# A change to a kernel

A Trainium2 kernel in raw Bass. Each change is traced through the code before it is run; then its result is given, and at the end why.

## The inputs

From the reference program:

~~~python
kernel_name = 'mk_perceiver_d1_seqx_r4_0eb1a5'
~~~

The reference program's inputs, by name, type and shape:

~~~text
x: float32 [1, 256, 256]
ctx_2048: float32 [1, 4096, 512]
mask_BxS2_if0: int32 [1, 4096]
L0_xattn_W_in: float32 [256, 256]
L0_xattn_b_in: float32 [256]
L0_xattn_g_res: float32 [256]
L0_xattn_g_init: float32 [512]
L0_attn_ln1_g: float32 [256]
L0_attn_ln1_b: float32 [256]
L0_attn_ln2_g: float32 [256]
L0_attn_ln2_b: float32 [256]
L0_attn_rms_in_w: float32 [256]
L0_attn_Wq: float32 [256, 256]
L0_attn_Wk: float32 [256, 256]
L0_attn_Wv: float32 [256, 512]
L0_attn_conv_q_w: float32 [256, 4]
L0_attn_conv_k_w: float32 [256, 4]
L0_attn_conv_v_w: float32 [512, 4]
L0_attn_Wa: float32 [256, 4]
L0_attn_dt_bias: float32 [4]
L0_attn_A_log: float32 [4]
L0_attn_Wb: float32 [256, 4]
L0_attn_Wg: float32 [256, 512]
L0_attn_o_norm_w: float32 [128]
L0_attn_Wo: float32 [512, 256]
L0_attn_W2: float32 [256, 256]
L0_attn_b2: float32 [256]
L0_ffn_Wr: float32 [256, 8]
L0_ffn_Wi: float32 [8, 256, 256]
L0_ffn_Wo: float32 [8, 256, 256]
~~~

## The kernel

This version passes the check below. Parts that the changes do not touch are left out, as marked.

~~~python
import concourse.bass as bass
from concourse import mybir
from contextlib import ExitStack
import numpy as np
T, D, P = 256, 256, 128
H, KD, VD, TAPS = 4, 64, 128, 4
E, LENS, CTXD = 8, 4096, 512
NBLK = T // P
LCOL = LENS // P
LN_EPS, RMS_EPS, QK_EPS = 1e-5, 1e-5, 1e-6
QC, KC, VC, GC, ABC, WCOLS = 0, 256, 512, 1024, 1536, 1544
LEVELS = (2, 4, 8, 16, 32)
ATANH = (1 / 15, 1 / 13, 1 / 11, 1 / 9, 1 / 7, 1 / 5, 1 / 3)
CONST = {}
_at = 0
for _name, _width in (("reset", 3 * LCOL), ("tri_lt", P), ("ident", P), ("iota16", 16), ("scol", 2),
                      ("mask_d", 16), ("mask_lt", 16), ("earlier", E * E), ("headones", 2),
                      ("decay", 3 * P), ("tri_le", P), ("tri_gt", P),
                      ("levels", 64 * (1 + len(LEVELS))), ("ident64", 64)):
    CONST[_name] = (_at, _at + _width)
    _at += _width
NFIRST = CONST["decay"][0]
NCONST = _at
G_RES, RMS_W, O_W, CONV, NCOLS = 0, 2, 4, 5, 5 + 8 * TAPS
R_GINIT, R_BIN, R_LN1G, R_LN1B, R_LN2G, R_LN2B, R_DTB, R_ALOG, NROWS = 0, 256, 512, 768, 1024, 1280, 1536, 1540, 1544
def shape_constants():
    c = np.zeros((P, NCONST), np.float32)
    def put(name, a):
        c[:a.shape[0], CONST[name][0]:CONST[name][1]] = a
# ... lines 30 to 37 left out
    L = np.where(lag >= 0, b * a ** np.maximum(lag, 0), 0.0)
# ... lines 39 to 41 left out
    for m in (1,) + LEVELS:
        up = (j[:, None] // m + 1 == j[None] // m) & (j[:, None] // m % 2 == 0)
        masks.append(np.tile(-up.astype(np.float32), (2, 1)))
    put("levels", np.concatenate(masks, 1))
    put("ident64", np.tile(np.eye(64), (2, 1)))
    put("headones", i[:, None] // KD == np.arange(2)[None])
    put("scol", i[:, None] + 1 + P * np.arange(2)[None])
    put("iota16", np.tile(np.arange(16), (P, 1)))
    put("earlier", np.tile((np.arange(E)[None] < np.arange(E)[:, None]).reshape(-1), (P, 1)))
    put("mask_d", np.eye(16))
    put("mask_lt", np.arange(16)[:, None] < np.arange(16)[None])
    put("reset", np.tile((np.arange(3 * LCOL) % LCOL != 0), (P, 1)))
    return c
def program(nc, A_x, A_ctx, A_lens, A_consts, A_cols, A_rows, A_b2, A_win, A_wcat, A_wo, A_w2, A_wr, A_wit, A_fwo, out):
    f32, f32r, bf16, i32 = mybir.dt.float32, mybir.dt.float32r, mybir.dt.bfloat16, mybir.dt.int32
    ALU, ACT, AX = mybir.AluOpType, mybir.ActivationFunctionType, mybir.AxisListType
    ctx = ExitStack()
    with ctx:
        def sb(name, shape, dt=f32):
            return ctx.enter_context(nc.sbuf_tensor(name, shape, dt))
        def sem(name):
            return ctx.enter_context(nc.semaphore(name))
        def sb_twice(name, later, shape, later_dt):
            with nc.sbuf_tensor(name, shape, f32) as first:
                pass
            return first, sb(later, shape, later_dt)
# ... lines 68 to 84 left out
        def C(name, parts=P):
            return consts[0:parts, CONST[name][0]:CONST[name][1]]
        ident = C("ident")
        def level_mask(i, r=slice(0, P)):
            at = CONST["levels"][0] + 64 * i
            return consts[r, at:at + 64].unsqueeze(1).broadcast_to([r.stop - r.start, H, 64])
# ... lines 91 to 162 left out
        AT2 = sb("AT2", [P, H, P])
        PT1 = sb("PT1", [P, H, T])
        PT2 = sb("PT2", [P, H, P])
        Ats = sb("Ats", [P, NBLK, H, P])
        X = sb("X", [P, NBLK, H, 64])
        XT = sb("XT", [P, NBLK, H, 64])
        U = sb("U", [P, NBLK, H, 64])
        U128 = sb("U128", [64, NBLK, H, 64])
        XTF = sb("XTF", [P, NBLK, H, P])
        vp = sb("vp", [P, NBLK, H, VD])
        F = sb("F", [P, NBLK, H, VD])
# ... lines 174 to 210 left out
        before = sb("before", [P, NBLK, E, E])
# ... lines 212 to 215 left out
        B = [ctx.enter_context(nc.psum_tensor(f"B{i}", [P, 512], f32)) for i in range(8)]
        names = """ld_x ld_ctx ld_lens ld_consts ld_cols ld_rows ld_b2 ld_win ld_wcat ld_wo ld_w2 ld_wr st_out
            ones_set eps_set var_a xn_ready cs_ready limbs_summed onehots_ready bounds_ready onehot_t dep_ready
            xb_ready x1_copied y_ready z0_ready var_1 z_ready hh_ready xT0 xT1 hT0 hT1 ctx_ss sd_ctx sd_a sd_b sd_z z_ss x_turned dep_done
            limb_offsets bound_counts cum_rows x1_done hh_turned ab_done gate_done ea_ready exp_a expA_ready
            decay_mm decay_exp masked_e ksq_ready kse_ready ksr_ready qsq_ready kk_done at_ready a_turned ats_ready
            x_base0 x_base1 xt_base0 xt_base1 u_done u_ready x_done x_ready xt_ready xt64_done xt64_ready u128_done u128_ready
            xt128_done xt128_ready xtf_diag v_turned vp_ready qk_done pt_ready qe_ready f_done r_done r_ready
            o_done osq_ready oms_ready sd_o og_ready og_turned ogt_ready enc_done base_ready var_2 sd_2 h2_ready
            h2_turned h2t0 h2t1 w2_done gelu_ready x2_ready var_3 rs_3 x3_ready x3_turned x3t0 x3t1 logits_done
            lsh_ready pe_ready moe_done moe_used wp_split wr_split x3_lo wp_done wp_ready dve_step pool_step conv_pool conv_q
            f_ready0 f_ready1 g_masked0 g_masked1 g_ready gate_mm k0_done k1_done kss_done ld_first pool_set
            q0_done q1_done qss_done silu_k silu_q silu_v v01_done v23_done v_copied tap_last0 tap_last1 tap_last2
            tap_last3 conv_k""".split()
        S = {n: sem(n) for n in names}
# ... lines 231 to 237 left out
        EARLY = 3
        wp_bank = (B[6], B[7], B[6], B[5], B[4], B[6], B[4], B[5])
        UB, XB = (B[1], B[6]), (B[7], B[0])
# ... lines 241 to 243 left out
        v_bank = (B[4], B[5])
        f_bank = ((B[7], B[0]), (B[1], B[6]))
        r_bank = (B[1], B[6])
        o_bank = ((B[2], B[3]), (B[4], B[5]))
        turn_bank = (B[7], B[0])
        sum_bank = (B[1], B[6])
# ... lines 250 to 270 left out
        def _(pool):
            n = [0]
            def link(ins):
                ins.then_inc(S["pool_step"], 1)
                n[0] += 1
                pool.wait_ge(S["pool_step"], n[0])
# ... lines 277 to 285 left out
            def split(hi, lo, of):
                link(pool.tensor_scalar(hi, of, 1.0, 0.0, ALU.mult, ALU.add))
                return pool.tensor_tensor(lo, of, hi.bitcast(f32), ALU.subtract)
            def split_wp(e):
                pool.wait_ge(S["wp_ready"], e + 1)
                split(wphi[:, e], wplo[:, e], wp[:, :, e]).then_inc(S["wp_split"], 1)
            pool.wait_ge(S["ld_x"], 16)
# ... lines 293 to 304 left out
            def convolve(tile, i):
                for lag in range(TAPS):
                    c = CONV + TAPS * tile + TAPS - 1 - lag
                    o = cv[:, tile] if lag == 0 else vtap[:, lag - 1, lag:T]
                    mul = pool.tensor_scalar(o, vraw[:, i, 0:T - lag], cols[:, c:c + 1], 0.0, ALU.mult, ALU.add)
                    link(mul)
                    if lag == 0:
                        continue
                    add = pool.tensor_tensor(cv[:, tile, lag:T], cv[:, tile, lag:T], o, ALU.add)
                    if lag < TAPS - 1:
                        link(add)
                add.then_inc(S["conv_pool"], 1)
# ... lines 317 to 320 left out
            pool.tensor_tensor(XT[:, 0], U[:, 0], C("ident64").unsqueeze(1).broadcast_to([P, H, 64]), ALU.add)\
                .then_inc(S["xt_base0"], 1)
            pool.wait_ge(S["v_copied"], 1)
            convolve(6, 0)
            pool.wait_ge(S["conv_pool"], 1)
# ... lines 326 to 328 left out
            for b in range(NBLK):
                pool.wait_ge(S["at_ready"], 4 * (b + 1))
                e = E1[:, :, 0:P] if b == 0 else E2[:]
                pool.tensor_tensor(e, e, C("tri_le").unsqueeze(1).broadcast_to([P, H, P]), ALU.mult)\
                    .then_inc(S["masked_e"], 1)
            pool.wait_ge(S["v_copied"], 2)
            pool.wait_ge(S["conv_pool"], 2)
            convolve(4, 0)
# ... lines 337 to 349 left out
        def _(act):
# ... lines 351 to 356 left out
            act.dma_start(b2row[:], A_b2).then_inc(S["ld_b2"], 16)
            def evac_wp(e):
                act.wait_ge(S["wp_done"], e + 1)
                act.activation(wp[:, :, e], wp_bank[e][:].rearrange("p (m d) -> p m d", m=2), ACT.Copy)\
                    .then_inc(S["wp_ready"], 1)
            act.wait_ge(S["var_a"], 1)
            act.activation(sd[:], mv[:, :, 1], ACT.Sqrt, scale=1.0 + RMS_EPS, bias=eps[:, 1:2]).then_inc(S["sd_a"], 1)
# ... lines 364 to 369 left out
            act.wait_ge(S["ld_cols"], 16)
            act.activation(xT[:, 1], B[1][:, 0:T], ACT.Copy, scale=cols[:, G_RES + 1:G_RES + 2]).then_inc(S["xT1"], 1)
            act.wait_ge(S["var_1"], 1)
            act.activation(sd1[:, 0], mv1[:, :, 1], ACT.Sqrt, bias=eps[:, 0:1]).then_inc(S["sd_b"], 1)
            act.activation(sd1[:, 1], mv1[:, :, 1], ACT.Sqrt, scale=1.0 + LN_EPS, bias=eps[:, 1:2]).then_inc(S["sd_b"], 1)
            evac_wp(0)
            for b in range(NBLK):
                act.wait_ge(S["z_ready"], b + 1)
# ... lines 378 to 381 left out
            for b in range(NBLK):
                act.wait_ge(S["z0_ready"], b + 1)
                act.activation(x1[:, b], B[3 + b][:, 0:D], ACT.Copy).then_inc(S["x1_copied"], 1)
            act.wait_ge(S["hh_turned"], 2)
            act.activation(hT[:, 1], B[1][:, 0:T], ACT.Copy, scale=cols[:, RMS_W + 1:RMS_W + 2]).then_inc(S["hT1"], 1)
            evac_wp(1)
            evac_wp(2)
            act.wait_ge(S["ld_rows"], 16)
            act.activation(expA[:], rows[:, R_ALOG:R_ALOG + H], ACT.Exp).then_inc(S["expA_ready"], 1)
            def last_tap(tile, done):
                act.wait_ge(S[done], 1)
                at = tile_at.get(tile, 0)
                act.activation(cv[:, tile], tile_bank[tile][:, at:at + T], ACT.Copy,
                               scale=cols[:, CONV + TAPS * tile + 3:CONV + TAPS * tile + 4]).then_inc(S[f"tap_last{tile}"], 1)
            def silu(tile, conv, done):
                act.wait_ge(S[conv[0]], conv[1])
                act.activation(sv[:, tile], cv[:, tile], ACT.Silu).then_inc(S[done], 1)
            act.wait_ge(S["ea_ready"], 1)
            act.activation(ex[:], ea[:], ACT.Exp).then_inc(S["exp_a"], 1)
            last_tap(2, "k0_done")
            last_tap(3, "k1_done")
            def silu_gate(b):
                act.wait_ge(S["gate_mm"], b + 1)
                act.activation(sg[:, b].rearrange("p h v -> p (h v)"), gate_bank[b][:], ACT.Silu)\
                    .then_inc(S["gate_done"], 1)
            def copy_v(i, done):
                act.wait_ge(S[done], 1)
                if i == 1:
                    act.wait_ge(S["conv_pool"], 2)
                act.activation(vraw[:].rearrange("p i t -> p (i t)"), B[4][:], ACT.Copy)\
                    .then_inc(S["v_copied"], 1)
            silu_gate(0)
            silu(2, ("conv_k", 1), "silu_k")
            silu(3, ("conv_k", 2), "silu_k")
            silu_gate(1)
            def decay(i, o):
                act.wait_ge(S["decay_mm"], i + 1)
                act.activation(o, decay_bank[i][:].rearrange("p (h t) -> p h t", h=H), ACT.Exp)\
                    .then_inc(S["decay_exp"], 1)
            decay(0, E1[:, :, 0:P])
            decay(1, E2[:])
            copy_v(0, "v23_done")
            for b in range(NBLK):
                act.wait_ge(S["a_turned"], b + 1)
                act.activation(Ats[:, b].rearrange("p h t -> p (h t)"), XB[b][:], ACT.Copy).then_inc(S["ats_ready"], 1)
                if b == 0:
                    decay(2, E1[:, :, P:T])
            last_tap(0, "q0_done")
            for level in range(len(LEVELS)):
                for b in range(NBLK):
                    act.wait_ge(S["x_done"], 2 * level + b + 1)
                    if level == len(LEVELS) - 1:
                        act.wait_ge(S["xt64_done"], b + 1)
                    act.activation(X[:, b].rearrange("p h t -> p (h t)"), XB[b][:, 0:256], ACT.Copy)\
                        .then_inc(S["x_ready"], 1)
                if level == 0:
                    last_tap(1, "q1_done")
                if level == 1:
                    act.activation(warm[:], eps[:, 0:1], ACT.Silu)
                    copy_v(1, "v01_done")
                if level == 2:
                    silu(0, ("conv_q", 1), "silu_q")
                    silu(1, ("conv_q", 2), "silu_q")
                    evac_wp(3)
                if level == 3:
                    evac_wp(4)
                    silu(4, ("conv_pool", 3), "silu_v")
                    silu(5, ("conv_pool", 4), "silu_v")
                    silu(6, ("conv_pool", 1), "silu_v")
                    silu(7, ("conv_pool", 2), "silu_v")
            act.wait_ge(S["pool_set"], 2)
            for b in range(NBLK):
                act.wait_ge(S["xt64_ready"], b + 1)
                for i in range(2):
                    r = slice(64 * i, 64 * i + 64)
                    ins = act.activation(XTF[r, b, :, r], XT[r, b], ACT.Copy)
                ins.then_inc(S["xtf_diag"], 1)
            def square_o(b):
                for p_ in range(2):
                    act.wait_ge(S["o_done"], 2 * b + p_ + 1)
                    act.activation(osq[:, b, 2 * p_:2 * p_ + 2].rearrange("p h v -> p (h v)"),
                                   o_bank[b][p_][:, 0:256], ACT.Square).then_inc(S["osq_ready"], 1)
            for b in range(NBLK):
                act.wait_ge(S["f_done"], 2 * b + 1)
                act.activation(F[:, b, 0:2].rearrange("p h v -> p (h v)"), f_bank[b][0][:, 0:256], ACT.Copy)\
                    .then_inc(S["f_ready0"], 1)
                if b == 0:
                    act.activation(warm[:], eps[:, 0:1], ACT.Sqrt)
                    square_o(0)
            for b in range(NBLK):
                if b == 1:
                    square_o(1)
                act.wait_ge(S["oms_ready"], b + 1)
                act.activation(osd[:, b], omv[:, b], ACT.Sqrt).then_inc(S["sd_o"], 1)
            evac_wp(5)
            for b in range(NBLK):
                act.wait_ge(S["og_turned"], b + 1)
                act.activation(ogT[:, b].rearrange("p h t -> p (h t)"), turn_bank[b][:], ACT.Copy,
                               scale=cols[:, O_W:O_W + 1]).then_inc(S["ogt_ready"], 1)
            for b in range(NBLK):
                act.wait_ge(S["var_2"], b + 1)
                act.activation(sd2[:, b:b + 1], mv2[:, b, 1:2], ACT.Sqrt, bias=eps[:, 0:1]).then_inc(S["sd_2"], 1)
            act.activation(warm[:], eps[:, 0:1], ACT.Gelu)
            act.wait_ge(S["h2_turned"], 2)
            act.activation(h2T[:, 1], turn_bank[1][:, 0:T], ACT.Copy).then_inc(S["h2t1"], 1)
            for b in range(NBLK):
                act.wait_ge(S["w2_done"], b + 1)
                act.activation(ge[:, b], sum_bank[b][:, 0:D], ACT.Gelu).then_inc(S["gelu_ready"], 1)
            act.activation(warm[:], eps[:, 0:1], ACT.Exp)
            evac_wp(6)
            evac_wp(7)
            act.wait_ge(S["x3_turned"], 2)
            act.activation(x3hi[:, 1], turn_bank[1][:, 0:T], ACT.Copy).then_inc(S["x3t1"], 1)
            act.wait_ge(S["lsh_ready"], 1)
            act.activation(pe_[:], lsh[:], ACT.Exp).then_inc(S["pe_ready"], 1)
        @block.tensor
        def _(pe):
            mm = pe.matmul
            def turn(src, banks, ready, done):
                for k in range(2):
                    for b in range(NBLK):
                        if k == 0:
                            pe.wait_ge(S[ready], b + 1)
                        ins = pe.transpose(banks[k][:, b * P:(b + 1) * P], src[:, b, k * P:(k + 1) * P], ident)
                    ins.then_inc(S[done], 1)
            def moe_product(e, halves=(0, 1)):
                pe.wait_ge(ld_moe[e // 2], 32)
                if e == 2:
                    pe.wait_ge(S["wp_ready"], 1)
                for m in halves:
                    for k in range(2):
                        ins = mm(wp_bank[e][:, m * D:(m + 1) * D], wit[:, e, k, m * P:(m + 1) * P], fwo[:, e, k],
                                 start=(k == 0), stop=(k == 1))
                if m == 1:
                    ins.then_inc(S["wp_done"], 1)
# ... lines 517 to 543 left out
            for b in range(NBLK):
                for k in range(2):
                    ins = mm(B[3 + b][:, 0:D], gT[:, k, b * P:(b + 1) * P], dep[:, k], start=False, stop=(k == 1))
                ins.then_inc(S["x1_done"], 1)
            moe_product(0)
            moe_product(1)
            moe_product(2, (0,))
            turn(hh, (B[0], B[1]), "hh_ready", "hh_turned")
            moe_product(2, (1,))
            pe.wait_ge(S["hT0"], 1)
            pe.wait_ge(S["hT1"], 1)
# ... lines 555 to 560 left out
            def project(tile):
                at, c = tile_at.get(tile, 0), tile_col[tile]
                for k in range(2):
                    ins = mm(tile_bank[tile][:, at:at + T], wcat[:, k, c:c + P], hT[:, k], start=(k == 0), stop=(k == 1))
                return ins
# ... lines 566 to 568 left out
            for b in range(NBLK):
                if b == 1:
                    pe.wait_ge(S["wp_ready"], 2)
                for k in range(2):
                    ins = mm(gate_bank[b][:], hT[:, k, b * P:(b + 1) * P], wcat[:, k, GC:GC + H * VD],
                             start=(k == 0), stop=(k == 1))
                ins.then_inc(S["gate_mm"], 1)
            def squares(sq, col, done):
                for b in range(NBLK):
                    for i in range(2):
                        at = col + H * b + 2 * i
                        ins = mm(small[:, at:at + 2], sq[:, i, b * P:(b + 1) * P], C("headones"), start=True, stop=True)
                ins.then_inc(S[done], 1)
            def gram(a0, done, parities=(0, 1)):
                for odd in parities:
                    r = slice(64 * odd, 64 * odd + 64)
                    for blk in range(NBLK):
                        for i in range(2):
                            at, t = (2 * blk + i) * P, slice(blk * P, (blk + 1) * P)
                            ins = mm(gram_bank[odd][:, at:at + P], sv[r, 2 + i, t], sv[r, a0 + i, t],
                                     start=True, stop=True)
                    ins.then_inc(S[done], 1)
            def cross_gram(a0, done):
                for odd in range(2):
                    r = slice(64 * odd, 64 * odd + 64)
                    for i in range(2):
                        ins = mm(cross_bank[odd][:, i * P:(i + 1) * P], sv[r, 2 + i, 0:P], sv[r, a0 + i, P:T],
                                 start=True, stop=True)
                    ins.then_inc(S[done], 1)
            pe.wait_ge(S["silu_k"], 2)
            gram(2, "kk_done")
            pe.wait_ge(S["g_masked0"], 1)
            mm(decay_bank[0][:], C("tri_gt"), gM[:, 0].rearrange("p h t -> p (h t)"), start=True, stop=True)\
# ... lines 602 to 610 left out
            def turn_a(b):
                pe.wait_ge(S["at_ready"], 4 * (b + 1))
                if b == 0:
                    pe.wait_ge(S["gate_done"], 2)
                for h in range(H):
                    src = AT1[:, h, 0:P] if b == 0 else AT2[:, h]
                    ins = pe.transpose(XB[b][:, h * P:(h + 1) * P], src, ident)
                ins.then_inc(S["a_turned"], 1)
            turn_a(0)
            pe.wait_ge(S["wp_ready"], 3)
            mm(decay_bank[2][:], C("tri_gt"), g[:, 0].unsqueeze(2).broadcast_to([P, H, P]), start=True, stop=False)
            mm(decay_bank[2][:], ones[:], gM[:, 1].rearrange("p h t -> p (h t)"), start=False, stop=True)\
                .then_inc(S["decay_mm"], 1)
            turn_a(1)
            pe.wait_ge(S["kse_ready"], 1)
            pe.wait_ge(S["v_copied"], 1)
            cross_gram(2, "kk_done")
            def tiles64(b, fn):
                for h in range(H):
                    for i in range(2):
                        ins = fn(h, slice(64 * i, 64 * i + 64))
                return ins
            def double_u(level, b):
                if level == 0:
                    pe.wait_ge(S["ats_ready"], b + 1)
                    pe.wait_ge(S[f"xt_base{b}"], 1)
                else:
                    pe.wait_ge(S["xt_ready"], 2 * (level - 1) + b + 1)
                tiles64(b, lambda h, r: mm(UB[b][r, 64 * h:64 * h + 64], Ats[r, b, h, r], XT[r, b, h],
                                           start=True, stop=True)).then_inc(S["u_done"], 1)
            def double_x(level, b):
                pe.wait_ge(S["u_ready"], 2 * level + b + 1)
                tiles64(b, lambda h, r: mm(XB[b][r, 64 * h:64 * h + 64], U[r, b, h], X[r, b, h],
                                           start=False, stop=True, skip_group_check=True))\
                    .then_inc(S["x_done"], 1)
            def turn_v(b):
                pe.wait_ge(S["wp_ready"], 5)
                pe.wait_ge(S["silu_v"], 4)
                if b == 1:
                    pe.wait_ge(S["qe_ready"], 1)
                for h in range(H):
                    ins = pe.transpose(v_bank[b][:, h * P:(h + 1) * P], sv[:, 4 + h, b * P:(b + 1) * P], ident)
                ins.then_inc(S["v_turned"], 1)
            for level in range(len(LEVELS)):
                for b in range(NBLK):
                    double_u(level, b)
                    if level == 0:
                        pe.wait_ge(S[f"x_base{b}"], 1)
                        mm(XB[b][:, 0:256], ident, X[:, b].rearrange("p h t -> p (h t)"), start=True, stop=True,
                           skip_group_check=True)
                if level == 0:
                    project(0).then_inc(S["q0_done"], 1)
                if level == 1:
                    pe.wait_ge(S["at_ready"], 12)
                    project(4)
                if level == 2:
                    moe_product(3, (0,))
                if level == 3:
                    pe.wait_ge(S["v_copied"], 2)
                    moe_product(4, (0,))
                if level == 4:
                    turn_v(0)
                for b in range(NBLK):
                    double_x(level, b)
                    if level == len(LEVELS) - 1:
                        tiles64(b, lambda h, r: mm(UB[b][r, 256 + 64 * h:256 + 64 * h + 64], X[r, b, h], U[r, b, h],
                                                   start=True, stop=True)).then_inc(S["xt64_done"], 1)
                if level == 0:
                    project(1).then_inc(S["q1_done"], 1)
                if level == 1:
                    project(5).then_inc(S["v01_done"], 1)
                if level == 2:
                    moe_product(3, (1,))
                if level == 3:
                    pe.wait_ge(S["silu_q"], 2)
                    gram(0, "qk_done", (0,))
                    moe_product(4, (1,))
                    pe.wait_ge(S["qsq_ready"], 2)
                    pe.wait_ge(S["wp_ready"], 4)
                    squares(qsq, 24, "qss_done")
                if level == 4:
                    turn_v(1)
                    gram(0, "qk_done", (1,))
            for b in range(NBLK):
                pe.wait_ge(S["xt64_ready"], b + 1)
                for h in range(H):
                    ins = mm(UB[b][0:64, 64 * h:64 * h + 64], Ats[64:P, b, h, 0:64], XT[64:P, b, h],
                             start=True, stop=True)
                ins.then_inc(S["u128_done"], 1)
            for b in range(NBLK):
                pe.wait_ge(S["u128_ready"], b + 1)
                pe.wait_ge(S["x_ready"], 2 * len(LEVELS) - 1 + b)
                for h in range(H):
                    ins = mm(UB[b][0:64, 256 + 64 * h:256 + 64 * h + 64], X[0:64, b, h], U128[:, b, h],
                             start=True, stop=True)
                ins.then_inc(S["xt128_done"], 1)
            def heads(banks, p_, lhs, rhs, start=True, stop=True):
                for i in range(2):
                    h = 2 * p_ + i
                    ins = mm(banks[p_][:, i * VD:(i + 1) * VD], lhs(h), rhs[:, h], start=start, stop=stop,
                             skip_group_check=True)
                return ins
            pe.wait_ge(S["xt128_ready"], 1)
            pe.wait_ge(S["xtf_diag"], 1)
            pe.wait_ge(S["x_ready"], 2 * len(LEVELS))
            pe.wait_ge(S["vp_ready"], 1)
            for p_ in range(2):
                heads(f_bank[0], p_, lambda h: XTF[:, 0, h], vp[:, 0]).then_inc(S["f_done"], 1)
            pe.wait_ge(S["vp_ready"], 2)
            cross_gram(0, "qk_done")
            pe.wait_ge(S["xt128_ready"], 2)
            for p_ in range(2):
                pe.wait_ge(S[f"f_ready{p_}"], 1)
                heads(r_bank, p_, lambda h: AT1[:, h, P:T], F[:, 0]).then_inc(S["r_done"], 1)
            pe.wait_ge(S["pt_ready"], 8)
            for p_ in range(2):
                heads(o_bank[0], p_, lambda h: PT1[:, h, 0:P], F[:, 0]).then_inc(S["o_done"], 1)
            pe.wait_ge(S["xtf_diag"], 2)
            pe.wait_ge(S["xt128_ready"], 2)
            for p_ in range(2):
                pe.wait_ge(S["r_ready"], p_ + 1)
                heads(f_bank[1], p_, lambda h: XTF[:, 1, h], R2).then_inc(S["f_done"], 1)
            pe.wait_ge(S["pt_ready"], 12)
            for p_ in range(2):
                pe.wait_ge(S[f"f_ready{p_}"], 2)
                for i in range(2):
                    h = 2 * p_ + i
                    o = o_bank[1][p_][:, i * VD:(i + 1) * VD]
                    mm(o, PT1[:, h, P:T], F[:, 0, h], start=True, stop=False, skip_group_check=True)
                    ins = mm(o, PT2[:, h], F[:, 1, h], start=False, stop=True, skip_group_check=True)
                ins.then_inc(S["o_done"], 1)
            moe_product(5)
            for b in range(NBLK):
                if b == 1:
                    pe.wait_ge(S["wp_ready"], 6)
                mm(sum_bank[b][:, 0:D], ident, y[:, b], start=True, stop=False)
            for b in range(NBLK):
                pe.wait_ge(S["og_ready"], 4 * (b + 1))
                for h in range(H):
                    ins = pe.transpose(turn_bank[b][:, h * P:(h + 1) * P], og[:, b, h], ident)
                ins.then_inc(S["og_turned"], 1)
            pe.wait_ge(S["ld_wo"], 16)
            for b in range(NBLK):
                pe.wait_ge(S["ogt_ready"], b + 1)
                for h in range(H):
                    ins = mm(sum_bank[b][:, 0:D], ogT[:, b, h], wo[:, h], start=False, stop=(h == H - 1))
                ins.then_inc(S["enc_done"], 1)
            def add_b2(b):
                pe.wait_ge(S["base_ready"], b + 1)
                mm(sum_bank[b][:, 0:D], ones[0:1, :], b2row[:], start=True, stop=False)
            pe.wait_ge(S["ones_set"], 1)
            pe.wait_ge(S["ld_b2"], 16)
            add_b2(0)
            turn(h2, turn_bank, "h2_ready", "h2_turned")
            add_b2(1)
            pe.wait_ge(S["ld_w2"], 16)
            pe.wait_ge(S["h2t0"], 1)
            pe.wait_ge(S["h2t1"], 1)
            for b in range(NBLK):
                for k in range(2):
                    ins = mm(sum_bank[b][:, 0:D], h2T[:, k, b * P:(b + 1) * P], w2[:, k], start=False, stop=(k == 1))
                ins.then_inc(S["w2_done"], 1)
            moe_product(6)
            moe_product(7)
            turn(x3, turn_bank, "x3_ready", "x3_turned")
            pe.wait_ge(S["x3t0"], 1)
            pe.wait_ge(S["x3t1"], 1)
            def expert_pair(b, pair, x, wts, start=False, stop=False):
                for k in range(2):
                    ins = mm(moe_bank[pair][:].rearrange("p (e d) -> p e d", e=2), x[:, k, b * P:(b + 1) * P],
                             wts[:, 2 * pair:2 * pair + 2, k], start=(start and k == 0), stop=(stop and k == 1))
                return ins
            for b in range(NBLK):
                for pair in range(E // 2):
# ... lines 785 to 790 left out
                    if b == 0 and pair == 0:
                        pe.wait_ge(S["wr_split"], 1)
                        pe.wait_ge(S["wp_ready"], 8)
                        pe.wait_ge(S["x3_lo"], 2)
                        for c in range(NBLK):
# ... lines 796 to 803 left out
        def _(dve):
            n = [0]
            def mark(ins):
                ins.then_inc(S["dve_step"], 1)
                n[0] += 1
                return n[0]
            def need(k):
                dve.wait_ge(S["dve_step"], k)
            def link(ins):
                need(mark(ins))
# ... lines 814 to 860 left out
            link(ts(pos_lo[:], pos[:], 15, None, ALU.bitwise_and))
            for oh, p_ in ((oh_hi, pos_hi), (oh_lo, pos_lo)):
                tt(oh[:], p_[:].unsqueeze(2).broadcast_to([P, LCOL, 16]),
                   C("iota16").unsqueeze(1).broadcast_to([P, LCOL, 16]), ALU.is_equal).then_inc(S["onehots_ready"], 1)
            dve.wait_ge(S["sd_ctx"], 1)
# ... lines 866 to 918 left out
            tap_at = {}
            def tap(tile, lag, done=None):
                if lag == 1:
                    dve.wait_ge(S[f"tap_last{tile}"], 1)
                else:
                    need(tap_at[tile])
                c, at = CONV + TAPS * tile + TAPS - 1 - lag, tile_at.get(tile, 0)
                ins = stt(cv[:, tile, lag:T], tile_bank[tile][:, at:at + T - lag], cols[:, c:c + 1], cv[:, tile, lag:T],
                          ALU.mult, ALU.add)
                if lag < TAPS - 1:
                    tap_at[tile] = mark(ins)
                else:
                    ins.then_inc(S[done], 1)
            dve.wait_ge(S["exp_a"], 1)
            k = mark(ts(sp[:, 0], ex[:, :, 0:H], 2.0, None, ALU.add))
# ... lines 934 to 936 left out
            tap(2, 1)
            need(k)
            k = mark(tt(sp[:, 2], ex[:, :, 0:H], sp[:, 1], ALU.mult))
            tap(3, 1)
            need(k)
            k = mark(tt(sp[:, 3], sp[:, 2], sp[:, 2], ALU.mult))
            tap(2, 2)
            need(k)
            k = mark(ts(poly[:, 0], sp[:, 3], ATANH[0], None, ALU.mult))
            tap(3, 2)
            need(k)
            k = mark(stt(poly[:, 1], poly[:, 0], ATANH[1], sp[:, 3], ALU.add, ALU.mult))
            tap(2, 3, "conv_k")
            need(k)
            k = mark(stt(poly[:, 2], poly[:, 1], ATANH[2], sp[:, 3], ALU.add, ALU.mult))
            tap(3, 3, "conv_k")
            need(k)
            for i in range(3, len(ATANH)):
                link(stt(poly[:, i], poly[:, i - 1], ATANH[i], sp[:, 3], ALU.add, ALU.mult))
            link(stt(poly[:, 7], poly[:, 6], 1.0, sp[:, 2], ALU.add, ALU.mult))
            link(stt(sp[:, 5], poly[:, 7], 2.0, sp[:, 4], ALU.mult, ALU.add))
            dve.wait_ge(S["expA_ready"], 1)
            stt(g[:], sp[:, 5], -1.0, expA[:].unsqueeze(1).broadcast_to([P, NBLK, H]), ALU.mult, ALU.mult)\
                .then_inc(S["g_ready"], 1)
            dve.wait_ge(S["g_ready"], 1)
            tt(gM[:, 0], C("tri_le").unsqueeze(1).broadcast_to([P, H, P]),
               g[:, 0].unsqueeze(2).broadcast_to([P, H, P]), ALU.mult).then_inc(S["g_masked0"], 1)
            dve.wait_ge(S["kss_done"], 1)
            ts(kse[:], small[:, 16:24].rearrange("p (b h) -> p b h", b=NBLK), QK_EPS, None, ALU.add)\
                .then_inc(S["kse_ready"], 1)
            dve.wait_ge(S["kse_ready"], 1)
            link(stt(cden[:], ex[:, :, H:2 * H], 1.0, kse[:], ALU.add, ALU.mult))
            link(dve.reciprocal(cfac[:], cden[:]))
            def scale_gram(blk, done, o, ready):
                if blk == 0:
                    dve.wait_ge(S[done], 2)
                for h in range(H):
                    at = (2 * blk + h // 2) * P
                    stt(o[:, h, 0:P], gram_bank[h % 2][:, at:at + P], cfac[:, blk, h:h + 1],
                        (E1, E2)[blk][:, h, 0:P], ALU.mult, ALU.mult).then_inc(S[ready], 1)
            def scale_cross(done, o, ready):
                dve.wait_ge(S[done], 4)
                for h in range(H):
                    at = h // 2 * P
                    stt(o[:, h, P:T], cross_bank[h % 2][:, at:at + P], cfac[:, 0, h:h + 1],
                        E1[:, h, P:T], ALU.mult, ALU.mult).then_inc(S[ready], 1)
            for b in range(NBLK):
                dve.wait_ge(S["decay_exp"], b + 1)
                scale_gram(b, "kk_done", (AT1, AT2)[b], "at_ready")
            dve.wait_ge(S["at_ready"], 8)
            for i in range(2):
                r = slice(64 * i, 64 * i + 64)
                k = mark(tt(U[r, 1], AT2[r, :, r], level_mask(0, r), ALU.mult))
            need(k)
            tt(XT[:, 1], U[:, 1], C("ident64").unsqueeze(1).broadcast_to([P, H, 64]), ALU.add)\
                .then_inc(S["xt_base1"], 1)
            for b in range(NBLK):
                dve.wait_ge(S[f"xt_base{b}"], 1)
                dve.transpose(X[:, b].rearrange("p h t -> p (h t)"),
                              XT[:, b].rearrange("p h t -> p (h t)")).then_inc(S[f"x_base{b}"], 1)
            def turned_v(b):
                dve.wait_ge(S["v_turned"], b + 1)
                tt(vp[:, b], v_bank[b][:].rearrange("p (h v) -> p h v", h=H),
                   ksr[:, b].unsqueeze(2).broadcast_to([P, H, VD]), ALU.mult).then_inc(S["vp_ready"], 1)
            for level in range(len(LEVELS)):
                last = level == len(LEVELS) - 1
                for b in range(NBLK):
                    dve.wait_ge(S["u_done"], 2 * level + b + 1)
                    if level >= 1:
                        dve.wait_ge(S["x_done"], 2 * (level - 1) + b + 1)
                    else:
                        dve.wait_ge(S[f"x_base{b}"], 1)
                    tt(U[:, b], UB[b][:, 0:256].rearrange("p (h t) -> p h t", h=H), level_mask(level + 1), ALU.mult)\
                        .then_inc(S["u_ready"], 1)
                if level == 0:
                    dve.wait_ge(S["decay_exp"], 3)
                    scale_cross("kk_done", AT1, "at_ready")
                if level == 1:
                    for lag in (1, 2):
                        tap(0, lag)
                        tap(1, lag)
                if level == 2:
                    tap(0, 3, "conv_q")
                    tap(1, 3, "conv_q")
                if level == 3:
                    for i in range(2):
                        dve.wait_ge(S["silu_q"], i + 1)
                        tt(qsq[:, i], sv[:, i], sv[:, i], ALU.mult).then_inc(S["qsq_ready"], 1)
                if last:
                    dve.wait_ge(S["ksr_ready"], 1)
                    turned_v(0)
                    dve.wait_ge(S["qss_done"], 1)
                    ts(qe[:], small[:, 24:32].rearrange("p (b h) -> p b h", b=NBLK), QK_EPS, QK_EPS * KD, ALU.add,
                       ALU.mult).then_inc(S["qe_ready"], 1)
                for b in range(NBLK):
                    if not last:
                        dve.wait_ge(S["x_ready"], 2 * level + b + 1)
                        dve.transpose(XT[:, b].rearrange("p h t -> p (h t)"),
                                      X[:, b].rearrange("p h t -> p (h t)")).then_inc(S["xt_ready"], 1)
                    else:
                        dve.wait_ge(S["xt64_done"], b + 1)
                        for i in range(2):
                            r = slice(64 * i, 64 * i + 32)
                            ins = dve.tensor_copy(XT[r, b, :, 32:64],
                                                  UB[b][r, 256:512].rearrange("p (h t) -> p h t", h=H)[:, :, 32:64])
                        ins.then_inc(S["xt64_ready"], 1)
            for b in range(NBLK):
                dve.wait_ge(S["u128_done"], b + 1)
                ts(U128[:, b], UB[b][0:64, 0:256].rearrange("p (h t) -> p h t", h=H), -1.0, None, ALU.mult)\
                    .then_inc(S["u128_ready"], 1)
            turned_v(1)
            for b in range(NBLK):
                dve.wait_ge(S["xt128_done"], b + 1)
                dve.tensor_copy(XTF[0:64, b, :, 64:P], UB[b][0:64, 256:512].rearrange("p (h t) -> p h t", h=H))\
                    .then_inc(S["xt128_ready"], 1)
            def copy_f(b):
                dve.wait_ge(S["f_done"], 2 * b + 2)
                dve.tensor_copy(F[:, b, 2:4].rearrange("p h v -> p (h v)"), f_bank[b][1][:, 0:256])\
                    .then_inc(S["f_ready1"], 1)
            dve.wait_ge(S["masked_e"], 2)
            scale_gram(0, "qk_done", PT1, "pt_ready")
            copy_f(0)
            scale_gram(1, "qk_done", PT2, "pt_ready")
            dve.wait_ge(S["vp_ready"], 2)
            for p_ in range(2):
                dve.wait_ge(S["r_done"], p_ + 1)
                tt(R2[:, 2 * p_:2 * p_ + 2], vp[:, 1, 2 * p_:2 * p_ + 2],
                   r_bank[p_][:, 0:256].rearrange("p (h v) -> p h v", h=2), ALU.subtract).then_inc(S["r_ready"], 1)
            scale_cross("qk_done", PT1, "pt_ready")
            copy_f(1)
            dve.wait_ge(S["qe_ready"], 1)
            dve.wait_ge(S["gate_done"], 2)
            for b in range(NBLK):
                dve.wait_ge(S["osq_ready"], 2 * (b + 1))
                link(dve.tensor_reduce(oms[:, b], osq[:, b], AX.X, ALU.add))
                stt(omv[:, b], oms[:, b], 1.0 / VD, qe[:, b], ALU.mult, ALU.add).then_inc(S["oms_ready"], 1)
                dve.wait_ge(S["sd_o"], b + 1)
                link(dve.reciprocal(ors[:, b], osd[:, b]))
                for h in range(H):
                    stt(og[:, b, h], o_bank[b][h // 2][:, h % 2 * VD:(h % 2 + 1) * VD], ors[:, b, h:h + 1], sg[:, b, h],
                        ALU.mult, ALU.mult).then_inc(S["og_ready"], 1)
            for b in range(NBLK):
                w = sum_bank[b][:, 0:D]
                dve.wait_ge(S["enc_done"], b + 1)
                link(dve.bn_stats(st2[:, b], w))
                dve.bn_aggr(mv2[:, b], st2[:, b]).then_inc(S["var_2"], 1)
                dve.wait_ge(S["var_2"], b + 1)
                stt(h0[:, b], w, mv2[:, b, 0:1], rows[:, R_LN2G:R_LN2G + D], ALU.subtract, ALU.mult)
                dve.wait_ge(S["sd_2"], b + 1)
                link(dve.reciprocal(rs2[:, b:b + 1], sd2[:, b:b + 1]))
                stt(h2[:, b], h0[:, b], rs2[:, b:b + 1], rows[:, R_LN2B:R_LN2B + D], ALU.mult, ALU.add)\
                    .then_inc(S["h2_ready"], 1)
                tt(base[:, b], w, x1[:, b], ALU.add).then_inc(S["base_ready"], 1)
            dve.wait_ge(S["h2_turned"], 1)
            dve.tensor_copy(h2T[:, 0], turn_bank[0][:, 0:T]).then_inc(S["h2t0"], 1)
            dve.wait_ge(S["base_ready"], 2)
            for b in range(NBLK):
                dve.wait_ge(S["gelu_ready"], b + 1)
                tt(x2[:, b], ge[:, b], base[:, b], ALU.add).then_inc(S["x2_ready"], 1)
                dve.wait_ge(S["x2_ready"], b + 1)
                link(dve.bn_stats(st3[:, b], x2[:, b]))
                dve.bn_aggr(mv3[:, b], st3[:, b]).then_inc(S["var_3"], 1)
            for b in range(NBLK):
# ... lines 1100 to 1108 left out
            def over(a):
                return a.unsqueeze(2).broadcast_to([P, NBLK, E])
# ... lines 1111 to 1142 left out
def kernel(**inputs):
# ... lines 1144 to 1148 left out
    def tiles(m, n):
        return _np.ascontiguousarray(m.reshape(n, P, -1).transpose(1, 0, 2))
    def columns(v, n):
        return v.reshape(n, P).T
    def taps(m, n):
        return m.reshape(n, P, TAPS).transpose(1, 0, 2).reshape(P, n * TAPS)
# ... lines 1155 to 1175 left out
    args = [nc.dram_tensor(f"in_{k}", v.shape, _mybir.dt.from_np(v.dtype), kind="ExternalInput").ap()
            for k, v in arrays.items()]
    args.append(nc.dram_tensor("out_0", (T, D), _mybir.dt.float32, kind="ExternalOutput").ap())
# ... lines 1179 to 1182 left out
~~~

## The check

Each version is built for the chip and then run in the instruction-level simulator with its race detector on. The run must end, and the outputs must be finite and agree with the reference within bounds. A version can fail by a data race, a semaphore race, a deadlock, NaN or inf, wrong values, a read of memory that it has not written, or a refusal by the build. The simulator fills memory that was never written with NaN and refuses most reads of bytes that still belong to an earlier tile. The race detector takes semaphore waits and drains, with what follows from them, as order. Queue order serves between TensorE's matmuls and transposes, except in the row-tile case below; on another engine it does not order a compute instruction's write after an earlier compute instruction's read, whatever the distance. It also counts as data races, when nothing orders them, two engines on one PSUM bank and 32-partition quadrant, reads included; two matmuls from different row tiles of one tiling mode into one bank and quadrant; and two Pool instructions in which different Q7 cores both read or both write the same 16 partitions, the cores being counted from each operand's start partition. A wait on an engine's compute instruction covers its earlier compute instructions. Most reads of SBUF or PSUM bytes last written under another tensor's name are refused, padding included.

## Change 1, to the kernel above

~~~diff
--- before.py
+++ after.py
@@ -444,7 +444,6 @@
                     silu(1, ("conv_q", 2), "silu_q")
                     evac_wp(3)
                 if level == 3:
-                    evac_wp(4)
                     silu(4, ("conv_pool", 3), "silu_v")
                     silu(5, ("conv_pool", 4), "silu_v")
                     silu(6, ("conv_pool", 1), "silu_v")
@@ -462,10 +461,12 @@
                     act.activation(osq[:, b, 2 * p_:2 * p_ + 2].rearrange("p h v -> p (h v)"),
                                    o_bank[b][p_][:, 0:256], ACT.Square).then_inc(S["osq_ready"], 1)
             for b in range(NBLK):
-                act.wait_ge(S["f_done"], 2 * b + 1)
-                act.activation(F[:, b, 0:2].rearrange("p h v -> p (h v)"), f_bank[b][0][:, 0:256], ACT.Copy)\
-                    .then_inc(S["f_ready0"], 1)
+                for p_ in range(2):
+                    act.wait_ge(S["f_done"], 2 * b + p_ + 1)
+                    act.activation(F[:, b, 2 * p_:2 * p_ + 2].rearrange("p h v -> p (h v)"),
+                                   f_bank[b][p_][:, 0:256], ACT.Copy).then_inc(S[f"f_ready{p_}"], 1)
                 if b == 0:
+                    evac_wp(4)
                     act.activation(warm[:], eps[:, 0:1], ACT.Sqrt)
                     square_o(0)
             for b in range(NBLK):
@@ -644,7 +645,7 @@
                                            start=False, stop=True, skip_group_check=True))\
                     .then_inc(S["x_done"], 1)
             def turn_v(b):
-                pe.wait_ge(S["wp_ready"], 5)
+                pe.wait_ge(S["v_copied"], 2)
                 pe.wait_ge(S["silu_v"], 4)
                 if b == 1:
                     pe.wait_ge(S["qe_ready"], 1)
@@ -665,9 +666,6 @@
                     project(4)
                 if level == 2:
                     moe_product(3, (0,))
-                if level == 3:
-                    pe.wait_ge(S["v_copied"], 2)
-                    moe_product(4, (0,))
                 if level == 4:
                     turn_v(0)
                 for b in range(NBLK):
@@ -684,19 +682,18 @@
                 if level == 3:
                     pe.wait_ge(S["silu_q"], 2)
                     gram(0, "qk_done", (0,))
-                    moe_product(4, (1,))
                     pe.wait_ge(S["qsq_ready"], 2)
                     pe.wait_ge(S["wp_ready"], 4)
                     squares(qsq, 24, "qss_done")
                 if level == 4:
                     turn_v(1)
-                    gram(0, "qk_done", (1,))
             for b in range(NBLK):
                 pe.wait_ge(S["xt64_ready"], b + 1)
                 for h in range(H):
                     ins = mm(UB[b][0:64, 64 * h:64 * h + 64], Ats[64:P, b, h, 0:64], XT[64:P, b, h],
                              start=True, stop=True)
                 ins.then_inc(S["u128_done"], 1)
+            gram(0, "qk_done", (1,))
             for b in range(NBLK):
                 pe.wait_ge(S["u128_ready"], b + 1)
                 pe.wait_ge(S["x_ready"], 2 * len(LEVELS) - 1 + b)
@@ -716,13 +713,15 @@
             pe.wait_ge(S["vp_ready"], 1)
             for p_ in range(2):
                 heads(f_bank[0], p_, lambda h: XTF[:, 0, h], vp[:, 0]).then_inc(S["f_done"], 1)
-            pe.wait_ge(S["vp_ready"], 2)
-            cross_gram(0, "qk_done")
+            moe_product(4)
             pe.wait_ge(S["xt128_ready"], 2)
             for p_ in range(2):
                 pe.wait_ge(S[f"f_ready{p_}"], 1)
                 heads(r_bank, p_, lambda h: AT1[:, h, P:T], F[:, 0]).then_inc(S["r_done"], 1)
-            pe.wait_ge(S["pt_ready"], 8)
+            pe.wait_ge(S["vp_ready"], 2)
+            pe.wait_ge(S["wp_ready"], 5)
+            cross_gram(0, "qk_done")
+            pe.wait_ge(S["pt_ready"], 6)
             for p_ in range(2):
                 heads(o_bank[0], p_, lambda h: PT1[:, h, 0:P], F[:, 0]).then_inc(S["o_done"], 1)
             pe.wait_ge(S["xtf_diag"], 2)
@@ -967,10 +966,9 @@
             dve.wait_ge(S["kse_ready"], 1)
             link(stt(cden[:], ex[:, :, H:2 * H], 1.0, kse[:], ALU.add, ALU.mult))
             link(dve.reciprocal(cfac[:], cden[:]))
-            def scale_gram(blk, done, o, ready):
-                if blk == 0:
-                    dve.wait_ge(S[done], 2)
-                for h in range(H):
+            def scale_gram(blk, done, o, ready, parities=(0, 1)):
+                dve.wait_ge(S[done], parities[-1] + 1)
+                for h in range(parities[0], H, 3 - len(parities)):
                     at = (2 * blk + h // 2) * P
                     stt(o[:, h, 0:P], gram_bank[h % 2][:, at:at + P], cfac[:, blk, h:h + 1],
                         (E1, E2)[blk][:, h, 0:P], ALU.mult, ALU.mult).then_inc(S[ready], 1)
@@ -1022,6 +1020,7 @@
                     for i in range(2):
                         dve.wait_ge(S["silu_q"], i + 1)
                         tt(qsq[:, i], sv[:, i], sv[:, i], ALU.mult).then_inc(S["qsq_ready"], 1)
+                    dve.wait_ge(S["masked_e"], 2)
                 if last:
                     dve.wait_ge(S["ksr_ready"], 1)
                     turned_v(0)
@@ -1040,30 +1039,26 @@
                             ins = dve.tensor_copy(XT[r, b, :, 32:64],
                                                   UB[b][r, 256:512].rearrange("p (h t) -> p h t", h=H)[:, :, 32:64])
                         ins.then_inc(S["xt64_ready"], 1)
+                if level == 3:
+                    for blk in range(NBLK):
+                        scale_gram(blk, "qk_done", (PT1, PT2)[blk], "pt_ready", (0,))
             for b in range(NBLK):
                 dve.wait_ge(S["u128_done"], b + 1)
                 ts(U128[:, b], UB[b][0:64, 0:256].rearrange("p (h t) -> p h t", h=H), -1.0, None, ALU.mult)\
                     .then_inc(S["u128_ready"], 1)
-            turned_v(1)
             for b in range(NBLK):
                 dve.wait_ge(S["xt128_done"], b + 1)
                 dve.tensor_copy(XTF[0:64, b, :, 64:P], UB[b][0:64, 256:512].rearrange("p (h t) -> p h t", h=H))\
                     .then_inc(S["xt128_ready"], 1)
-            def copy_f(b):
-                dve.wait_ge(S["f_done"], 2 * b + 2)
-                dve.tensor_copy(F[:, b, 2:4].rearrange("p h v -> p (h v)"), f_bank[b][1][:, 0:256])\
-                    .then_inc(S["f_ready1"], 1)
-            dve.wait_ge(S["masked_e"], 2)
-            scale_gram(0, "qk_done", PT1, "pt_ready")
-            copy_f(0)
-            scale_gram(1, "qk_done", PT2, "pt_ready")
+            turned_v(1)
+            scale_gram(0, "qk_done", PT1, "pt_ready", (1,))
             dve.wait_ge(S["vp_ready"], 2)
             for p_ in range(2):
                 dve.wait_ge(S["r_done"], p_ + 1)
                 tt(R2[:, 2 * p_:2 * p_ + 2], vp[:, 1, 2 * p_:2 * p_ + 2],
                    r_bank[p_][:, 0:256].rearrange("p (h v) -> p h v", h=2), ALU.subtract).then_inc(S["r_ready"], 1)
+            scale_gram(1, "qk_done", PT2, "pt_ready", (1,))
             scale_cross("qk_done", PT1, "pt_ready")
-            copy_f(1)
             dve.wait_ge(S["qe_ready"], 1)
             dve.wait_ge(S["gate_done"], 2)
             for b in range(NBLK):
~~~

### Trace

1. Hunks in order.
 - ACT level 3 loses `evac_wp(4)`.
 - ACT's F loop now copies both halves of `f_bank[b]`, into `f_ready0` and `f_ready1`. For b=0 it then runs `evac_wp(4)` (B[4]).
 - `turn_v` waits `v_copied` 2 in place of `wp_ready` 5.
 - PE level 3 loses the `v_copied` wait and both halves of `moe_product(4)`.
 - `gram(0, "qk_done", (1,))` moves behind the `u128_done` matmuls.
 - `moe_product(4)` lands after the block 0 f heads. `cross_gram(0)` moves behind the r heads with waits `vp_ready` 2 and `wp_ready` 5. The wait before the `o_bank[0]` heads falls from `pt_ready` 8 to 6.
 - `scale_gram` gains `parities`.
 - DVE waits `masked_e` 2 in level 3, and runs parity 0 of both blocks at the end of that level.
 - DVE tail: `turned_v(1)` moves, `copy_f` goes, and parity 1 is split, block 0 before the R2 loop and block 1 after it.

2. ACT's F copies: are the semaphores right? PE raises `f_done` to 1, 2 for block 0 and 3, 4 for block 1. ACT waits 1, 2, then 3, 4. Each of `f_ready0` and `f_ready1` gets one increment per block, and PE waits for values 1 and 2 on each. ACT may read PSUM and write fp32 SBUF. The second-half bytes F[:, b, 2:4] now come from ACT, and PE's r, o and block 1 reads stand behind `f_ready1`. Closed.

3. B[4] users. Project 4/5 leaves data in B[4], copied by `copy_v(1)`, which gives `v_copied` 2. `turn_v(0)` waits on exactly that. `turned_v(0)` on DVE reads B[4] and raises `vp_ready` to 1. PE waits `vp_ready` 1 before the f heads, so `moe_product(4)` into B[4] is behind that read. `evac_wp(4)` needs `wp_done` 5, the fifth product, which fits. `cross_gram(0)` waits `wp_ready` 5 and `vp_ready` 2. B[5] for `turn_v(1)`: wp 3 left it by `wp_ready` 4, waited on in level 3, and `qe_ready` covers `small`. These hold.

4. Does `scale_gram` count correctly? With (0, 1): wait 2, step 3-2=1, h=0..3, as before. With (0,): wait 1, step 2, h=0, 2. With (1,): wait 2, h=1, 3. `pt_ready` therefore runs: level 3 block 0 gives 1, 2; block 1 gives 3, 4; tail block 0 parity 1 gives 5, 6; block 1 parity 1 gives 7, 8; `scale_cross` gives 9 to 12. `qk_done` runs 1 (level 3), 2 (after u128), 3 and 4 (cross). `scale_cross` waits 4. No count is short.

5. Could a cycle arise? DVE level 3 waits `masked_e` 2, which Pool raises after `at_ready` 4 and 8, both before the levels. DVE then waits `qk_done` 1, which PE gives in level 3 after `silu_q` 2, raised in ACT's level 2. PE's `qsq_ready` 2 precedes DVE's wait in DVE order. In the tail, PE's cross waits `wp_ready` 5, which ACT gives before `square_o(0)`. `square_o(0)` waits `o_done`, which needs `pt_ready` 6. DVE reaches 6 without any r or o result. No cycle appears in printed lines; Pool's unseen lines with `split_wp` cannot be checked.

6. What does the wait of 6 protect? `o_bank` block 0 is (B[2], B[3]). `gram_bank` is among lines left out, so its banks need deducing from printed use in the passing version. Parity 1 was written in level 4 after `turn_v(1)`. At that time UB (B[1], B[6]) still held the xt64 results DVE reads, and XB (B[7], B[0]) still held the X that ACT may be copying; a gram write there would have collided with them. B[5] held the turned V of block 1, not yet waited on. B[4] is likely excluded: the old `cross_gram(0)` waited only on `vp_ready` 2, while `o_bank[1]` comes later.

7. The B[4] exclusion needs a firmer ground. The passing `cross_gram(2)` waits `v_copied` 1 (B[4]) and `kse_ready`, and `cross_gram(0)` waited `vp_ready` 2, the drain of (B[4], B[5]); also `o_bank[1]` on B[4], B[5] waits `pt_ready` 12, the cross count. So the cross banks are B[4] and B[5]. Old `cross_gram(0)` ran without any `pt_ready` wait while DVE's `scale_gram` reads of the q grams could be running, which a gram bank at B[4] or B[5] would have made a conflict. The grams, each 512 columns wide, thus occupy B[2] and B[3], one per parity, which also explains the old wait of 8 before `o_bank[0]`.

8. Trace the new end. DVE: `scale_gram(0, ..., (1,))` ends at 6; then `turned_v` results and `r_done` 1, 2 for R2; then `scale_gram(1, "qk_done", PT2, "pt_ready", (1,))` reads `gram_bank[1][:, at:at + P]` with at=256 (h=1) and 384 (h=3), all 128 partitions. PE: `r_done` 2, `cross_gram(0)`, `pe.wait_ge(S["pt_ready"], 6)`, then heads into B[2] columns 0:256 and B[3] columns 0:256, all 128 partitions.

9. Is there some other order between them? PE's last waits before those heads are `f_ready`, `vp_ready` 2, `wp_ready` 5 and `pt_ready` 6, and every DVE increment among them comes before the block 1 parity 1 read. DVE's last waits on PE before that read are `r_done` 2 and `qk_done` 2, both from PE work earlier than the o heads. Neither side follows the other. Columns are disjoint, 0:256 against 256:512, so values can survive, but the Trainium skill's page "PSUM — Partial Sum Buffer" says a TensorE write and a VectorE read in one bank and quadrant collide even at disjoint columns. Whichever of B[2] or B[3] holds parity 1, the o heads write both.

10. Remaining places. PT1[:, h, 0:P] for all h is complete at 6, so the operand is good. Block 1's o heads wait 12, so PT2 and cross reads are covered. The r heads on B[1], B[6] wait `xt128_ready` 2.

11. Weighing: counts, operands and progress hold. The unordered pair is PE's o write and DVE's block 1 odd-head gram read in one PSUM bank, absent from every wait chain. A bank conflict reported as a data race is the forecast; the only uncertainty is the hidden definition of `gram_bank`.

Verdict before the run: it fails with a data race (chance of passing: 6 in 100).

### Result

The version failed with a data race.

~~~text
PsumBankConflict: PSUM bank conflict (core 0): DVE READ(B3) and the earlier PE WRITE(B3) both use PSUM bank 3, partitions 0-31, and nothing orders them: the earlier instruction is PE instruction #357 and engine DVE is only synchronized with PE instructions through #349.
Prior Instruction I-827 :  PE Matmult out=[dt.float32@B3_set+128:[[512, 128], [1, 128]]] in=[dt.float32@F_set+384:[[1024, 128], [1, 128]], dt.float32@PT1_set+768:[[1024, 128], [1, 128]]] start_tensor_calc=True stop_tensor_calc=True tile_size=(128, 128) tile_position=(0, 0)  update:S[o_done]++1
Current Instruction I-1276 : DVE TensorScalarPtr wait:S[qk_done]>=2 out=[dt.float32@PT2_set+128:[[512, 128], [1, 128]]] in=[dt.float32@B3_set+256:[[512, 128], [1, 128]], dt.float32@cfac_set+5:[[8, 128], [1, 1]], dt.float32@E2_set+128:[[512, 128], [1, 128]]] op0=AluOpType.mult reverse0=False op1=AluOpType.mult reverse1=False apply_transpose=False is_tensor_scalar_addr=False is_scalar_tensor_tensor=True is_tensor_tensor_scan=False negate_second_output=False  update:S[pt_ready]++1
~~~

## Trying a fix

Step 9 found this: the PE write of B3 with `o_done` is the block 0 o head on `PT1`; the DVE read at B3+256 into `PT2_set+128` is head 1 of block 1, increment 7. The lowered `pt_ready` wait misses increments 7 and 8.

~~~diff
--- before.py
+++ after.py
@@ -722,5 +722,5 @@
             pe.wait_ge(S["wp_ready"], 5)
             cross_gram(0, "qk_done")
-            pe.wait_ge(S["pt_ready"], 6)
+            pe.wait_ge(S["pt_ready"], 8)
             for p_ in range(2):
                 heads(o_bank[0], p_, lambda h: PT1[:, h, 0:P], F[:, 0]).then_inc(S["o_done"], 1)
~~~

Count 8 follows both odd-head reads of block 1, so the o heads enter B3 after them. DVE reaches 8 needing only `r_done` 2, `vp_ready` 2 and `qk_done` 2, all raised by work before this wait, so no cycle forms. `scale_cross` comes later and is not awaited here. The remaining risk is a second fault in left-out lines, such as Pool's `split_wp` order or the hidden banks. Chance of passing: 90 in 100.

The patched version passed the check.

The run confirms that waiting for 8 ends the race; it was not run on a chip. The patch cures the fault and gives up the overlap of the block 0 o heads with the R2 loop and block 1's odd-head reads. The first pair, in B[2], likely needs no 8; no run tested that. "needing only" is false: DVE first waits `masked_e`, `v_turned`, `u128_done` and `xt128_done` 2 too, among others. The patched run ended, so none of these waits closed a cycle.

## Why change 1 failed

The deciding rule, in the check and in "PSUM — Partial Sum Buffer", is that two engines may not touch one bank and quadrant unordered, even at disjoint columns. The unchanged kernel had `pt_ready` 8 there, after all parity 0 and 1 reads of both blocks. A run on a chip could go wrong: that page measured collisions that raise an error and spoil the read.

The trace in hindsight. The forecast was right, by the real cause. Step 9 decided it, on the counts of steps 4 and 8, which hold.

Too mild in step 9, though its next clause names the collision: "so values can survive". On a chip, disjoint columns give no protection; the skill page has colliding readers mostly getting wrong data.

Steps 6 and 7 rested on left-out lines: `gram_bank` and the cross banks were inferred from waits. The message settles that parity 1 lies in B3. It does not show the parity 0 bank or the cross banks. Step 5 left Pool's unseen lines open; the patched version, which leaves Pool alone, ended.

To carry over. When a split or reordered series of PSUM reads lets a wait count be lowered, check that every read by another engine of the bank and quadrant about to be written, other columns and blocks included, is still ordered before or after the write, by the new count or by another wait. Covering only the operand that the next matmul needs is not enough.
